# A change to a kernel

A Trainium2 kernel in Tile. Each change is traced through the code before it is run; then its result is given, and at the end why.

## The inputs

From the reference program:

~~~python
kernel_name = 'mk_xattn_seq_d2_seqx_r4_93c8c7'
~~~

The reference program's inputs, by name, type and shape:

~~~text
x: float32 [4, 512, 320]
ctx_768: float32 [4, 1601, 192]
L0_xattn_n1_g: float32 [320]
L0_xattn_n1_b: float32 [320]
L0_xattn_q1: float32 [320, 320]
L0_xattn_k1: float32 [320, 320]
L0_xattn_v1: float32 [320, 320]
L0_xattn_o1_w: float32 [320, 320]
L0_xattn_o1_b: float32 [320]
L0_xattn_n2_g: float32 [320]
L0_xattn_n2_b: float32 [320]
L0_xattn_q2: float32 [320, 320]
L0_xattn_k2: float32 [192, 320]
L0_xattn_v2: float32 [192, 320]
L0_xattn_o2_w: float32 [320, 320]
L0_xattn_o2_b: float32 [320]
L0_xattn_n3_g: float32 [320]
L0_xattn_n3_b: float32 [320]
L0_xattn_ff_w1: float32 [320, 2560]
L0_xattn_ff_b1: float32 [2560]
L0_xattn_ff_w2: float32 [1280, 320]
L0_xattn_ff_b2: float32 [320]
L1_xattn_n1_g: float32 [320]
L1_xattn_n1_b: float32 [320]
L1_xattn_q1: float32 [320, 320]
L1_xattn_k1: float32 [320, 320]
L1_xattn_v1: float32 [320, 320]
L1_xattn_o1_w: float32 [320, 320]
L1_xattn_o1_b: float32 [320]
L1_xattn_n2_g: float32 [320]
L1_xattn_n2_b: float32 [320]
L1_xattn_q2: float32 [320, 320]
L1_xattn_k2: float32 [192, 320]
L1_xattn_v2: float32 [192, 320]
L1_xattn_o2_w: float32 [320, 320]
L1_xattn_o2_b: float32 [320]
L1_xattn_n3_g: float32 [320]
L1_xattn_n3_b: float32 [320]
L1_xattn_ff_w1: float32 [320, 2560]
L1_xattn_ff_b1: float32 [2560]
L1_xattn_ff_w2: float32 [1280, 320]
L1_xattn_ff_b2: float32 [320]
~~~

## The kernel

This version passes the check below. Parts that the changes do not touch are left out, as marked.

~~~python
from collections import deque
from contextlib import ExitStack
import concourse.bass as bass
import concourse.tile as tile
from concourse import mybir
from concourse.masks import make_identity
from concourse._compat import with_exitstack
F32 = mybir.dt.float32
F32R = mybir.dt.float32r
I32 = mybir.dt.int32
AF = mybir.ActivationFunctionType
ALU = mybir.AluOpType
AX = mybir.AxisListType
PSUM = bass.MemoryType.PSUM
B, N, D = 4, 512, 320
# ... lines 16 to 20 left out
P = 128
NQ = N // P
# ... lines 23 to 50 left out
def slices(n, k):
    out, at = [], 0
    for i in range(k):
        w = n // k + (i < n % k)
        out.append((at, w))
# ... lines 56 to 59 left out
def kernel_body(ctx: ExitStack, tc: tile.TileContext, x, context, ws, out):
    nc = tc.nc
    dma = nc.sync.dma_start
    const = ctx.enter_context(tc.tile_pool(name="const", bufs=1))
    wpool = ctx.enter_context(tc.tile_pool(name="weights", bufs=1))
    one = ctx.enter_context(tc.tile_pool(name="one", bufs=1))
    two = ctx.enter_context(tc.tile_pool(name="two", bufs=2))
    three = ctx.enter_context(tc.tile_pool(name="three", bufs=3))
    shared = ctx.enter_context(tc.tile_pool(name="shared", bufs=1))
    prs = ctx.enter_context(tc.tile_pool(name="prs", bufs=9))
# ... lines 70 to 72 left out
    ident = const.tile([P, P], F32, name="ident")
    make_identity(nc, ident)
# ... lines 75 to 82 left out
    nmax = [const.tile([P, HG, 3, NQ], F32, name=f"nmax{i}") for i in range(2)]
# ... lines 84 to 88 left out
    fill = prs.tile([P, N], F32, tag="pr", name="fill")
    nc.vector.memset(fill, 1.0)
    room = {"turn": 0, "first": 0}
    def take_rooms(l):
# ... lines 93 to 103 left out
        room["in"] = [part(2 * CTX).rearrange("p (c d) -> p c d", d=CTX) for _ in range(2)]
        room["turned"] = [part(2 * CTX).rearrange("p (k w) -> p k w", k=KB) for _ in range(2)]
# ... lines 106 to 115 left out
    xs = [const.tile([P, NQ, D], F32, name=f"x{b}") for b in range(B)]
    loaded = {}
    def load_x(b):
        src = x[b].rearrange("(c p) d -> p c d", p=P)
        def part(t):
            dma(out=xs[b][:, t], in_=src[:, t])
            loaded[b] = clock["round"] if t == NQ - 1 else 1 << 30
        return [lambda t=t: part(t) for t in range(NQ)]
# ... lines 124 to 136 left out
    def now(fs):
        for f in fs:
            f()
# ... lines 140 to 151 left out
    def load_bias(l, i):
        if i > 2:
            l, i = l + 1, i - 3
        if l < L:
            load_row(brow[(3 * l + i) % 2], ws[l][("o1_b", "o2_b", "ff_b2")[i]])
# ... lines 157 to 202 left out
    def load_first(l, cols):
        n = 2 * FF // 5
        return [
# ... lines 206 to 209 left out
            for k, at, _ in FK
            for c in (i * n for i in cols)
        ]
    class Unit:
        def __init__(self, l, kind, b, g):
            self.l, self.kind, self.b, self.g = l, kind, b, g
            self.cross = kind == "cross"
            self.rows_of = None
            self.nkeys = S2 if self.cross else N
# ... lines 219 to 221 left out
            self.open = 4 if self.cross else 2
# ... lines 223 to 228 left out
            self.steps = 2 * self.nch if kind != "ff" else 2 * NHC + NQ
# ... lines 230 to 235 left out
        def kT(self):
            return kbuf[(1, 0, 2)[self.m % 3] if self.cross else 2 * (self.m % 4 == 3)]
        @property
        def q(self):
            if not self.cross and self.m % 4 == 3:
                return kbuf[2][:, N : 3 * N].rearrange("p (e n) -> p e n", e=2)
            return qbuf[3 if self.early else self.m % 3 if self.cross else self.m % 4]
        def queries(self, rows, e, t=None):
            if not self.cross:
                return self.q[rows, e, :] if t is None else self.q[rows, e, t * P : (t + 1) * P]
            q = self.q.rearrange("p d n -> p (d n)").rearrange("p (i d n) -> p d i n", i=2, d=2)
            return q[rows, e] if t is None else q[rows, e, t // 2, t % 2 * P : (t % 2 + 1) * P]
        def places(self):
            if self.cross:
# ... lines 250 to 253 left out
        def is_free(self, what):
            owned = self.cross or self.m % 4 == 3
# ... lines 256 to 260 left out
    units = []
    for l in range(L):
        for kind in ("self", "cross"):
            for b in range(B):
                for g in range(G):
                    units.append(Unit(l, kind, b, g))
        for b in range(B):
            units.append(Unit(l, "ff", b, 0))
    at = 0
    for i, u in enumerate(units):
# ... lines 271 to 273 left out
    attn = [u for u in units if u.kind != "ff"]
    for i, u in enumerate(attn):
        u.n = i
        u.before = attn[i - 1] if i else None
        u.m = (i % (2 * B * G)) % (B * G)
        u.early = u.cross and u.m == 0
        u.k0 = 0 if u.cross or u.m % 4 == 3 else u.m % 4 * N
# ... lines 281 to 284 left out
    chains = {n: deque() for n in ("divide", "project", "norm", "scale", "context", "early", "proj", "values")}
    clock = {"round": 0, "credit": 0.0, "lights": 0, "tiles": None, "ff": False}
    ALIKE = ("project", "early", "proj", "values")
    LIGHT = 0.01
    stage = [0] * B
    start = {"on": True}
# ... lines 291 to 295 left out
    def bank(name):
        i = min(range(NB), key=lambda i: bank_free[i])
        assert bank_free[i] < HELD, name
        t = psum.tile([P, 512], F32, tag=f"bank{i}", name=name)
        bank_of[id(t)] = [i, t, bank_free[i], 0.0]
        bank_free[i] = HELD
        return t
# ... lines 303 to 306 left out
    def busy(engine, us, *tiles):
        expect[engine] = max([expect[engine]] + [bank_of[id(t)][3] + 0.05 for t in tiles]) + us
        for t in tiles:
            bank_free[bank_of[id(t)][0]] = expect[engine] + 0.09
    def warm(n):
        ps = bank("wps")
        for _ in range(n):
            nc.tensor.matmul(ps[:, : 4 * P], lhsT=ident, rhs=fill, start=True, stop=True)
        written(0.86 * n, ps)
        busy("act", 0.0, ps)
    def yes():
        return True
    def add(chain, cost, f, due, ready=yes, soon=yes):
        chains[chain].append((cost if isinstance(cost, tuple) else (cost,), due, ready, soon, f))
    def late_by(n):
        if clock["tiles"] is None or sum(chains[n][0][0]) < 0.1:
            return 0
        return 0 if (n in ALIKE) == clock["tiles"] else 3
    def pick():
        heads = [
            (q[0][1] + late_by(n), n)
            for n, q in chains.items()
            if q and q[0][2]() and q[0][3]() and (q[0][0][0] != LIGHT or clock["lights"])
        ]
        return min(heads)[1] if heads else None
    def run(chain):
        costs, _, ready, _, f = chains[chain].popleft()
        assert ready(), chain
        f()
        clock["credit"] -= sum(costs)
    def pace():
        todo = []
        for q in chains.values():
            due = 1 << 30
            for costs, d, *_ in reversed(q):
                due = min(due, d)
                todo.append((due, sum(costs)))
        most = total = 0.0
        for due, cost in sorted(todo):
            total += cost
            most = max(most, total / max(1, due - clock["round"]))
        return most
    def next_cost():
        name = pick()
        return None if name is None else sum(chains[name][0][0])
    def tick():
        clock["round"] += 1
        clock["credit"] = max(-2.0, min(4.0, clock["credit"] + pace()))
    def steps(beside, lights=1):
        tick()
        clock["lights"] = lights
        clock["tiles"] = True if beside is None else None
        done = 0
        while True:
            name = pick()
            if name is None:
                break
            cost = sum(chains[name][0][0])
            if cost >= 0.1:
                share = (2.2, 1.1) if beside else (9.0, 9.0) if beside is False else (0.5, 0.75, 1.5)
                least = cost * share[done] if done < len(share) else 3.0
                if clock["credit"] < (3.0 if beside is False else least):
                    break
                done += 1
                if clock["tiles"] is not None:
                    clock["tiles"] = name in ALIKE
            run(name)
            if cost == LIGHT:
                clock["lights"] -= 1
        clock["tiles"] = None
        carry()
    def until(test, name):
# ... lines 379 to 396 stand in the diff
        eng.tensor_tensor(y, y, z, ALU.mult)
    hn_used = []
    EARLIER = 14
    LANDS = (4, 2)
    bands = deque()
    readers = []
    def may_overwrite():
        return len(readers) < 2 or readers[-2]()
    def add_norm(l, b, i, put, done, due):
        xb = xs[b]
        s = {}
        alone = i == 2 and b > 0 or i == 0
        def stats(t):
            if t == 0:
                hn_used.append(b)
                s["mv"] = two.tile([P, NQ, 2], F32, tag="mv", name="mv")
            st = three.tile([P, 6], F32, tag="st6", name="st6")
            nc.vector.bn_stats(st, xb[:, t, :])
            nc.vector.bn_aggr(s["mv"][:, t, :], st)
# ... lines 416 to 425 stand in the diff
                s["turned"] = one.tile([P, DB, NQ, SLOT], F32, tag="hturned", name="hturned")
            s["hn"] = one.tile([P, D], F32, tag="hn", name="hn")
            (nc.vector if alone else nc.gpsimd).tensor_scalar(
                s["hn"], xb[:, t, :], s["mv"][:, t, 0:1], s["rstd"][:, t : t + 1], ALU.subtract, ALU.mult,
            )
            if alone:
                busy("dve", 0.4)
            s["round"] = clock["round"]
        def blocks(t):
            nc.vector.transpose(s["turned"][:, :, t, :], s["hn"])
            busy("dve", 0.45)
            s["round"] = clock["round"]
        def place():
            s["hT"] = two.tile([P, 3, N], F32, tag="hT", name="hT")
            readers.append(done)
        def move(part, band):
            k, k0, n, to = part
            dma(
                out=s["hT"][to : to + n, k, band * P : (band + 1) * P],
                in_=s["turned"][band * SLOT : (band + 1) * SLOT, k0 : k0 + n // SLOT].rearrange("p k t w -> p k (t w)"),
            )
            if band == P // SLOT - 1:
                moved[k] = clock["round"]
            left[0] -= 1
            if not left[0]:
                hn_used.remove(b)
        def spread():
            place()
            for part in parts:
                for band in range(P // SLOT):
                    bands.append((clock["round"] + 1, lambda part=part, band=band: move(part, band)))
        def affine(k, n):
            nc.gpsimd.tensor_scalar(
                s["hT"][:n, k], s["hT"][:n, k], lng[i][:n, k : k + 1], lnb[i][:n, k : k + 1], ALU.mult, ALU.add,
            )
            s["scaled"] = clock["round"]
        def biased(t):
            nc.gpsimd.tensor_tensor(xb[:, t, :], xb[:, t, :], brow[(3 * l + i) % 2], ALU.add)
        def plain(t):
            if t == 0:
# ... lines 466 to 472 stand in the diff
                )
            if start["on"]:
                busy("dve", 0.45)
            s["round"] = clock["round"]
        def turn(k, at, n):
# ... lines 478 to 485 stand in the diff
            src = ps[:n].rearrange("p (t i w) -> p t i w", t=NQ, w=SLOT)
            if start["on"] and k == 1:
                nc.vector.tensor_scalar(to, src, lng[i][:n, k : k + 1], lnb[i][:n, k : k + 1], ALU.mult, ALU.add)
            else:
                nc.scalar.activation(to, src, AF.Identity, bias=lnb[i][:n, k : k + 1], scale=lng[i][:n, k : k + 1])
            if k == 2:
                for t in range(NQ):
                    biased(t)
                hn_used.remove(b)
                put(s["hT"])
        first = i == 0 and (l == 0 or b > 1) or i == 1 and b == 0
        ahead = 0 if first or i == 2 and b else EARLIER
        parts = [(0, 0, P, 0), (1, 4, 96, 0), (2, 7, 96, 0)]
        if i == 2:
            parts = [(0, 0, P, 0), (1, 4, P, 0), (2, 8, REST, 0), (2, 8, REST, REST)]
        sooner = 4 if first and not start["on"] else 0
        left, moved = [len(parts) * P // SLOT], {}
        def later(n, key="round"):
            return lambda: clock["round"] >= s[key] + n
        def together(f):
            return [lambda ts=ts: [f(t) for t in ts] for ts in (((0, 1), (2, 3)) if i == 2 and b else ((0,), (1,), (2,), (3,)))]
        for t, f in enumerate(together(stats)):
            add(
                "norm", LIGHT, f, due - ahead - 22 - sooner + t,
                (lambda: stage[b] == 3 * l + i and not hn_used and b in loaded) if t == 0 else yes,
                (lambda: b == 0 or clock["round"] >= loaded[b] + 5) if t == 0 else yes,
            )
        for step in range(2):
            add(
                "norm", 0.0 if step else LIGHT, lambda step=step: root(step), due - ahead - 18 - sooner + step, yes,
                (lambda: clock["round"] > s["round"]) if step else yes,
            )
        if first:
            for t in range(NQ):
                add("norm", LIGHT if start["on"] else 0.0, lambda t=t: plain(t), due - 13 - sooner + t, yes, later(1))
            for k, at, n in HK:
                add(
                    "norm", 0.58, lambda k=k, at=at, n=n: turn(k, at, n), due - 6 + 2 * k,
                    may_overwrite if k == 0 else yes, later(1 if k or start["on"] else 4),
                )
            return
        if alone:
            for t, f in enumerate(together(lambda t: (normalise(t), blocks(t)))):
                add("norm", LIGHT, f, due - ahead - 13 + t, yes, yes if t else later(1))
        else:
            for t in range(NQ):
                add("norm", 0.0, lambda t=t: normalise(t), due - ahead - 17 + 3 * t, yes, later(1))
                add("norm", LIGHT, lambda t=t: blocks(t), due - ahead - 15 + 3 * t, yes, later(2))
        add("norm", 0.0, spread, due - ahead - 6, may_overwrite, later(1))
        def there(k):
            return lambda: k in moved and (k < 2 or not left[0])
        def landed(k):
            return lambda: clock["round"] >= moved[k] + LANDS[i == 2 and b > 0] and clock["round"] > s.get("scaled", 0)
        for k, n in enumerate((P, P, P) if i == 2 else (P, 96, 96)):
            add("scale", 0.0, lambda k=k, n=n: affine(k, n), due - 6 + k, there(k), landed(k))
        add("scale", 0.0, lambda: put(s["hT"]), due - 2, yes, later(1, "scaled"))
        for t in range(NQ):
            add(
                "scale", 0.0, lambda t=t: (biased(t), s.update(scaled=clock["round"])), due - 2 + t, yes,
                later(1, "scaled"),
            )
    def until_normed(test):
        while not test():
            if chains["scale"] and chains["scale"][0][2]():
                run("scale")
            elif bands:
                bands.popleft()[1]()
            else:
                run("norm")
    CGRP = [(c0, min(2, NC2 - c0)) for c0 in range(0, NC2, 2)]
    ctx_in = {}
    def load_context(b, i):
# ... lines 558 to 575 left out
    def add_turned(b, due, gap):
        s = {}
        def turn(i):
            c0, n = CGRP[i]
            t, _ = ctx_in.pop((b, i))
            s[i] = room["turned"][i % 2]
            for c in range(n):
                nc.vector.transpose(s[i][:, :, c * 32 : (c + 1) * 32], t[:, c, :])
                busy("dve", 0.3)
# ... lines 585 to 590 left out
        for i in range(len(CGRP)):
            at = due - gap * (len(CGRP) - i)
            add("context", LIGHT, lambda i=i: turn(i), at, yes, lambda i=i: clock["round"] >= ctx_in[b, i][1] + 4)
            add("context", 0.0, lambda i=i: save(i), at + 1, yes, lambda: clock["round"] >= s["round"] + 1)
    def add_context(b, put, due, free):
        s = {}
        def load(k):
            if k == 0:
                s["cT"] = room["context"][b % 2]
            for i, (at, w) in enumerate(BANDS):
                dma(
                    out=s["cT"][:, k, at : at + w],
                    in_=saved[b][i * 32 : (i + 1) * 32, k * 3 : (k + 1) * 3, :w],
                )
            s["round"] = clock["round"]
        def later(n):
            return lambda: clock["round"] >= s["round"] + n
        for k in range(2):
            add("context", 0.0, lambda k=k: load(k), due - 14 + 2 * k, free if k == 0 else yes, later(2) if k else yes)
        add("context", 0.0, lambda: put(s), due - 2, yes, later(5))
    def lead(u):
        if u.i == 0:
            return 0
        return units[u.i - (AHEAD - 1 if u.early else 2 if u.m == 0 else 1)].start
# ... lines 615 to 620 left out
    def carry():
        room = 4
        for _, what, u in sorted(movers):
# ... lines 624 to 638 left out
    def add_proj(u):
        chain = "early" if u.early else "proj"
        due = lead(u) - (9 if u.cross else 24)
        keys_due = due - 10 if u.cross else due
        first = units[u.i - u.g]
        if u.g == 0:
            def done_with(v):
                return v.made["kv"] == G and v.vmade[1] == v.nch
            if u.cross and not u.early:
                def free():
                    return u.b < 2 or done_with(units[u.i - 2 * G])
# ... lines 650 to 653 left out
            def hold():
                until_normed(lambda: "h" in u.own)
                u.hT = u.own["h"]
                if not u.cross:
                    u.kvT = u.own["h"]
            if u.cross:
                add(chain, 0.0, hold_context, keys_due - 2, yes, lambda: "kv" in u.own)
            else:
                add(chain, 0.0, hold, due - 4, yes, lambda: "h" in u.own)
        def staged(w):
            users.append(u)
            return two.tile([P, 2 * N], F32, tag="halves", name="halves")[:, : 2 * w].rearrange("p (d n) -> p d n", d=2)
        def move(of, pairs, may, gap=0):
            def f():
                pending[of] -= 1
                u.moving[of] = clock["round"]
                for to, src in pairs():
                    queue = nc.sync
                    if start["on"]:
                        queue = (nc.sync, nc.scalar)[room["first"] % 2]
                        room["first"] += 1
                    queue.dma_start(out=to.bitcast(F32), in_=src)
                u.open -= 1
                if not u.open:
                    u.when = -9 if start["on"] else clock["round"]
            pending[of] += 1
            u.moves[of].append((f, may, gap))
            u.moving[of] = clock["round"]
            if (u.i, of, u) not in movers:
                movers.append((u.i, of, u))
        def staging_free():
            return len(users) < 2 or not users[-2].moves["q"] and (start["on"] or clock["round"] >= users[-2].moving["q"] + 4)
# ... lines 686 to 691 left out
        def both(part):
            w = N // 2
            at = part * w
            ps = bank("qkps")
            written(1.4, ps)
            busy("act", 0.4, ps)
            for k, _, n in HK:
# ... lines 699 to 728 left out
        def queries():
            w = N // 2
            ps = bank("qps")
            written(1.41, ps)
            busy("act", 0.33, ps)
            for k, _, n in HK:
# ... lines 735 to 752 left out
        def keys_of_context(part):
            at, w = KCUT[part]
            ps = bank("kps")
# ... lines 756 to 780 left out
        if not u.cross:
            for part in range(2):
                add(chain, (0.46,) * 3, lambda part=part: both(part), due - 2 + 2 * part, lambda part=part: part or staging_free())
        else:
            for part, (_, w) in enumerate(KCUT):
                add(
                    chain, 0.05 + w * 8 / 2400, lambda part=part: keys_of_context(part),
                    keys_due - 2 * (len(KCUT) - 1 - part), lambda part=part: part or keys_free(),
                )
            if u.g == 0:
                add(chain, 0.0, hold, due - (6 if u.g == 0 and not u.early else 4), yes, lambda: "h" in u.own)
            add(chain, (0.477,) * 3, queries, due - (4 if u.g == 0 and not u.early else 2), staging_free)
    def taken(to, part, ps, us):
        if False:
            nc.vector.tensor_copy(to, part)
            busy("dve", us, ps)
        else:
            nc.scalar.copy(to, part)
            busy("act", us, ps)
    def add_values(u):
        parts_k = CK if u.cross else HK
        wv = wv2 if u.cross else wv1
        def values(i, c):
            h0, h1 = PARTS[i]
            w = (h1 - h0) * DH
            ps = bank("vps")
# ... lines 807 to 809 left out
            for k, _, n in parts_k:
# ... lines 811 to 820 left out
        for i, g in enumerate((0, 2)):
            user = attn[u.n - (4, 1)[i]] if u.n else None
            w = (PARTS[i][1] - PARTS[i][0]) * DH
            def free(c, user=user):
                return u.kvT is not None and (user is None or user.valued > min(c, user.nch - 1))
            for c in range(u.nch):
                add(
                    "values", 0.05 + w / 600 * len(parts_k), lambda i=i, c=c: values(i, c),
                    units[u.i + g].start + 2 * c, lambda c=c, free=free: free(c),
                )
    def max_pairs(u):
        spans = [(at, min(512, u.nkeys - at)) for at in range(0, u.nkeys, 512)]
        if u.cross:
# ... lines 834 to 837 left out
        u.pm = two.tile([P, NQ, HG, ns], F32, tag="pm", name="pm") if ns > 1 else None
        def one_tile(j, t, s):
# ... lines 840 to 850 left out
            def reduce():
                nc.vector.tensor_reduce(to, own[0][:, :w], AX.X, ALU.max)
                busy("dve", 0.065 + w * 0.00104, *own)
            return (j,), [lambda e=e: product(e) for e in range(2)], reduce, own, lambda: own.append(bank("sps"))
        def rest_tiles(heads):
            at, n = spans[-1]
            w = n + n % 2
            pss = []
            def product(t):
                for e in range(2):
                    for j, ps in zip(heads, pss):
                        nc.tensor.matmul(
                            ps[:, t * w : (t + 1) * w],
                            lhsT=u.queries(slice(j * SLOT, (j + 1) * SLOT), e, t),
                            rhs=u.kT[j * SLOT : (j + 1) * SLOT, at : at + w],
                            start=(e == 0),
                            stop=(e == 1),
                        )
            def reduce():
                for j, ps in zip(heads, pss):
                    nc.vector.tensor_reduce(
                        u.pm[:, :, j, ns - 1], ps[:, : NQ * w].rearrange("p (t w) -> p t w", w=w)[:, :, :n], AX.X, ALU.max,
                    )
                    busy("dve", 0.6, ps)
            return heads, [lambda t=t: (product(t), product(t + 1)) for t in range(0, NQ, 2)], reduce, pss, lambda: pss.extend(bank("sps") for _ in heads)
        def entry(*tiles):
            return [lambda x=x: one_tile(*x) for x in tiles]
        if not u.cross:
            return [
                deque((False, entry((a, t, 0), (b, t, 0))) for t in range(NQ))
                for a, b in ((2, 3), (0, 1))
            ]
        out = []
        for first, (a, b) in enumerate(((2, 3), (0, 1))):
            wide = {j: deque((j, t, s) for s in range(2) for t in range(NQ)) for j in (a, b)}
            slim = {j: deque((j, t, 2) for t in range(NQ)) for j in (a, b)}
            q = deque()
            turn = 0
            for i in range(13):
                if i == 12:
                    q.append((False, [lambda a=a, b=b: rest_tiles((a, b))]))
                elif i % 2 == first or i > 7:
                    j, k = ((a, b), (b, a))[turn % 2]
                    turn += 1
                    q.append((True, entry(slim[j].popleft(), wide[k].popleft())))
                else:
                    q.append((False, entry(wide[a].popleft(), wide[b].popleft())))
            assert not any(wide.values()) and not any(slim.values())
            out.append(q)
        return out
    def max_reduce(u):
        if u.pm is not None:
            nc.vector.tensor_reduce(
                u.nm[:, :, 0, :].rearrange("p j t -> p t j"), u.pm, AX.X, ALU.max,
            )
            busy("dve", 0.25)
    def max_end(u):
        top, high, low = (u.nm[:, :, i, :] for i in range(3))
        nc.vector.tensor_reduce(
            high.bitcast(F32R), top.rearrange("p j (t o) -> p j t o", o=1), AX.X, ALU.max, negate=True
        )
        nc.vector.tensor_reduce(
            low, u.nm[:, :, 0:2, :].rearrange("p j e t -> p j t e"), AX.X, ALU.add, negate=True
        )
        turned = two.tile([P, SLOT], F32, tag="turned", name="turned")
        nc.vector.transpose(turned.rearrange("p (j c) -> p j c", j=HG), u.nm[:, :, 1:3, :].rearrange("p j e t -> p j (e t)"))
        busy("dve", 0.6)
        slots = u.rows.bitcast(F32).rearrange("(g s) n -> s g n", s=DH)[0].rearrange("g (t r) -> g t r", t=NQ)
# ... lines 919 to 925 stand in the diff
            errands.appendleft((clock["round"] + 1, yes, rows))
        else:
            rows()
    def add_finish(u):
        when = [clock["round"]]
        def since(i, n):
            return lambda: len(when) > i and clock["round"] >= when[i] + n
        def turn():
            way = o_way[u.b % 2]
            dma(out=way[:, u.g * HG : (u.g + 1) * HG].rearrange("s j n -> j s n"), in_=u.o)
            if u.g == G - 1:
                held["written"] += 1
                errands.append((clock["round"] + 3, yes, sums))
        def sums():
            den = two.tile([P, N], F32, tag="rT", name="den")[:, : H * N // P]
            dma(out=den, in_=o_way[u.b % 2][DH].rearrange("h n -> (h n)").rearrange("(p c) -> p c", p=P))
            when.append(clock["round"])
            def invert():
                nc.vector.reciprocal(den, den)
                busy("dve", 0.75)
                when.append(clock["round"])
            def save():
                dma(out=r_way[u.b % 2].rearrange("h n -> (h n)").rearrange("(p c) -> p c", p=P), in_=den)
                errands.append((clock["round"] + 3, lambda: held["open"] < 1, read))
            add("divide", LIGHT, invert, r - 20, yes, since(1, 3))
            add("divide", 0.0, save, r - 20, yes, since(2, 1))
        def read():
            held["read"] += 1
            held["open"] += 1
            aT = one.tile([P, 3, N], F32, tag="aT", name="aT")
            way, part = o_way[u.b % 2], {}
            def load(k, at, n):
                heads = slice(at // DH, (at + n) // DH)
                part[k] = two.tile([P, N], F32, tag="rT", name="rT")
                dma(out=aT[:n, k, :], in_=way[:DH, heads])
                dma(
                    out=part[k][:n],
                    in_=r_way[u.b % 2][heads].rearrange("(o j) n -> o j n", o=1).to_broadcast([DH, n // DH, N]),
                )
                when.append(clock["round"])
            def divide(k, n):
                nc.gpsimd.tensor_tensor(aT[:n, k, :], aT[:n, k, :], part[k][:n], ALU.mult)
            for k, at, n in DK[:2]:
                load(k, at, n)
# ... lines 970 to 976 stand in the diff
            cols = slice(part * D // 2, (part + 1) * D // 2)
            ps = bank("ops")
            written(0.93, ps)
            busy("dve", 0.3, ps)
            for k, at, n in DK:
                for f, m in tiles_of(P):
                    nc.tensor.matmul(
                        ps[f : f + m, : D // 2],
                        lhsT=aT[:n, k, f * NQ + t * SLOT : f * NQ + t * SLOT + m],
                        rhs=wo[:n, k, cols],
                        start=(k == 0),
                        stop=(k == 2),
                    )
            nc.vector.tensor_tensor(xs[u.b][:, t, cols], ps[:, : D // 2], xs[u.b][:, t, cols], ALU.add)
        def end(aT):
            now = clock["round"]
            for t in range(NQ):
                for part in range(2):
                    add(
                        "project", (0.317,) * 3, lambda t=t, part=part: project(aT, t, part),
                        now + 2 + u.nch * t + u.nch // 2 * part, yes, lambda: clock["round"] >= now + 1,
                    )
            add("project", 0.0, done, now + 2 + u.nch * NQ)
        def done():
            held["open"] -= 1
            after(u)
        r = when[0]
        add("divide", 0.0, turn, r - 20, lambda: u.g or held["written"] < held["read"] + 2, since(0, 2))
    late = []
    def flush():
        for f in late:
            f()
        late.clear()
    def round_of(products):
        free = [0] * HG
        slots = {}
        for rows, passes, then, tiles, take in [f() for f in products]:
            at = max(free[j] for j in rows)
            for i, p in enumerate(passes):
                slots.setdefault(at + i, []).append((p, None if i else take, then if i == len(passes) - 1 else None, tiles))
            for j in rows:
                free[j] = at + len(passes)
        expect["pe"] += 0.11
        for at in sorted(slots):
            for _, take, _, tiles in slots[at]:
                if take:
                    take()
                    expect["pe"] = max([expect["pe"]] + [bank_of[id(t)][2] + 0.05 for t in tiles])
            expect["pe"] += 0.228
            for p, _, then, tiles in slots[at]:
                p()
                if then:
                    for t in tiles:
                        bank_of[id(t)][3] = expect["pe"] + 0.17
            for _, _, then, _ in slots[at]:
                if then:
                    then()
        expect["pe"] += 0.1
    def main(u, give, nxt):
        pr, raised = {}, {}
        for todo in [e for e in errands if e[2] is u.rows_of]:
            errands.remove(todo)
            todo[2]()
        def score(c, j):
# ... lines 1041 to 1051 left out
            def exponential():
# ... lines 1053 to 1055 left out
                busy("act", 0.515, *own)
                raised[c] = expect["act"]
            return (j,), [lambda e=e: product(e) for e in range(3)], exponential, own, lambda: own.append(bank("st"))
        last = nxt is None or nxt.kind == "ff"
        def values(c):
            r = min(P, u.nkeys - c * P)
            if u.g in (0, 2):
                until(lambda: units[u.i - u.g].vmade[u.g // 2] > c, "values")
            ps = bank("av")
# ... lines 1065 to 1076 left out
            busy("dve" if last else "act", 0.52, ps)
# ... lines 1078 to 1088 left out
        for c in range(u.nch):
# ... lines 1090 to 1093 left out
            else:
                halves = []
                for odd in range(2):
# ... lines 1097 to 1100 left out
                    halves.append((not slim, [lambda j=j: score(c, j) for j in ((2, 3) if odd else (0, 1))] + pair))
                round_of([f for _, half in sorted(halves, key=lambda h: h[0]) for f in half])
            u.scored = c + 1
            if extra and u.cross:
                round_of(extra[0])
            flush()
            late.append(lambda c=c: values(c))
            if extra and not u.cross:
                round_of(extra[0])
            if last and c == u.nch - 1:
                for _ in range(4):
                    begin(units[u.i + 1])
            steps(None, 1 if extra or c == u.nch - 1 else 2)
            for i, e in enumerate(extra[1:]):
                if i and next_cost() is not None:
                    run(pick())
# ... lines 1117 to 1123 left out
    norms = deque(u for u in units if u.g == 0)
    def add_norms(i):
        while norms and norms[0].i <= i + ((1 if norms[0].b else 3) if norms[0].kind == "ff" else AHEAD + 1 if norms[0].early else 8):
# ... lines 1127 to 1129 left out
            else:
                def done(u=u):
                    return u.made["q"] == G and (u.cross or u.made["k"] == G and u.vmade[1] == u.nch)
                due = lead(u) - ((10 if u.early else 12) if u.cross else 28)
                add_norm(u.l, u.b, int(u.cross), lambda t, u=u: u.own.update(h=t), done, due)
    def natural(tokens):
        return tokens.rearrange("p (i t w) -> p t i w", t=NQ, w=SLOT)
# ... lines 1137 to 1146 left out
    def begin(u):
# ... lines 1148 to 1150 left out
        if k == 0:
            until_normed(lambda: u.hT is not None)
            begun.append(bank("fps"))
        else:
            begun.append(begun[-1])
        first_layer(u, ORDER[0], i, k, begun[-1], k == 0, False)
        written(0.86, begun[-1])
    def ff_main(u, give, nxt):
        done = 0
        def beside(room, n):
# ... lines 1161 to 1165 left out
            if done == u.steps - 1 and nxt is not None and nxt.kind != "ff":
# ... lines 1167 to 1169 left out
            for _ in range(n - 1):
# ... lines 1171 to 1194 left out
        def gate(c, pss):
# ... lines 1196 to 1198 left out
            busy("act", 0.6, pss[1])
            busy("dve", 0.66, pss[0])
        def banks():
            return [[bank("fps") for _ in range(2)] for _ in range(2)]
        pss = None
        for j, c in enumerate(ORDER):
            ahead = pss is not None
            some = []
            if not ahead:
# ... lines 1208 to 1210 left out
                pss = [some, [bank("fps") for _ in range(2)]] if some else banks()
# ... lines 1212 to 1224 left out
        ff_read.append(u)
        for t in range(NQ):
            ps = bank("yps")
# ... lines 1228 to 1237 left out
            busy("dve", 0.45, ps)
# ... lines 1239 to 1244 left out
    def before(u):
        if u.kind == "cross" and u.g == 1 and u.b + 1 < B or u.kind == "self" and u.m == EARLY - 3:
            b = u.b + 1 if u.cross else 0
            if u.l == 0:
                load_context(b, 0)
                load_context(b, 1)
                if u.cross:
# ... lines 1252 to 1254 left out
        if u.kind == "cross" and u.m == B * G - 1:
            take_weights()
            loads.extend(load_first(u.l, (0, 1, 3)) + load_ff(u.l)[2])
        if u.kind == "cross" and u.m == B * G - 3:
            take_rests()
            small, rests, _ = load_ff(u.l)
            loads.extend(small + rests)
        if u.kind == "cross" and u.m == B * G - 2:
            loads.extend(load_first(u.l, (4, 2)))
        if u.kind == "self" and u.m == EARLY - 1 and u.l == 0:
            add_turned(0, units[u.i + 1].start + 22, 2)
        if u.kind == "self" and u.m == EARLY:
            add_context(0, lambda s: units[u.i - u.m + B * G].own.update(kv=s["cT"]), u.start + 36, yes)
    def after(u):
        stage[u.b] += 1
        if u.b == B - 1:
            load_bias(u.l, ("self", "cross", "ff").index(u.kind) + 2)
            if u.kind == "self":
                loads.extend(load_out(u.l, "o2_w"))
            if u.kind == "cross" and u.l + 1 < L:
# ... lines 1275 to 1282 left out
    def at_hand(v):
        return v.when is not None and clock["round"] >= v.when + 4
    def at_once(v):
        chain = "early" if v.early else "proj"
        while not v.keyed:
            if not chains[chain][0][2]():
                for w in attn:
                    for todo in w.moves.values():
                        while todo and todo[0][1]():
                            todo.popleft()[0]()
            run(chain)
        for todo in v.moves.values():
            while todo:
                assert todo[0][1]()
                todo.popleft()[0]()
    def giver(u):
        ahead, coming = [], []
        for v in units[u.i + 1 : u.i + AHEAD + 1]:
            if v.kind == "ff":
                break
            coming.append(v)
            if v.i <= u.i + 2 or v.early:
                ahead.append(v)
                if v.pairs is None:
                    v.pairs = max_pairs(v)
        owed = 0.0
        last = clock["round"]
        def give(h, alone=False):
            nonlocal owed, last
            rounds = []
            went = clock["round"] - last if alone else 1
            last = clock["round"]
            total = 0
            most = 0.0
            urgent = None
            for v in coming:
                if v not in ahead:
                    total += v.steps
                    continue
                total += left(v)
                rest = v.start - (7 if alone else 4) - clock["round"]
                if rest > 0:
                    most = max(most, (total - rest * (not alone)) / (2 * rest))
                if left(v) and (rest == 1 or alone and rest < 1):
                    urgent = urgent or v
                    owed = max(owed, 1.0 if alone and rest > -4 else (left(v) + 1) // 2)
            owed += most * went if total else 0.0
            while owed >= 1.0 and any(left(v) for v in ahead) and not (alone and rounds and rest > -4):
                hand = [v for v in ahead if left(v) and all(v.pairs) and at_hand(v)]
                if not hand and ahead[0].start - 4 - clock["round"] > 1:
                    break
                v = hand[0] if hand else next(v for v in ahead if left(v))
                if u.kind == "self" and ahead[-1].early and urgent is None:
                    v = ahead[-1]
                    if v not in hand:
                        break
                at_once(v)
                rounds.append([f for q in v.pairs if q for f in q.popleft()[1]])
                owed -= 1.0
            owed = min(owed, 2.0)
            for v in ahead:
                mine = v.pairs[h % 2]
                if mine and not alone and at_hand(v):
                    return mine.popleft(), rounds
            return (False, []), rounds
        return give
# ... lines 1349 to 1389 stand in the diff
        add_proj(u)
    for i, u in enumerate(units):
        nxt = units[i + 1] if i + 1 < len(units) else None
        before(u)
        if u.kind == "ff":
            flush()
            now(loads)
            loads.clear()
            until_normed(lambda: u.hT is not None)
        clock["ff"] = u.kind == "ff"
        add_norms(i)
        for k in (3, SOON, AHEAD):
            v = units[i + k] if i + k < len(units) else None
            if v is not None and v.kind != "ff" and k == (SOON if not v.cross else AHEAD if v.early else 3):
                add_proj(v)
                if v.g == 0:
                    add_values(v)
        (ff_main if u.kind == "ff" else main)(u, giver(u), nxt)
_INS = ["x", "ctx_768"] + [f"L{l}_xattn_{n}" for l in range(L) for n in NAMES]
def kernel(**inputs):
    import numpy as _np
    import concourse.bacc as _bacc
    import concourse.tile as _tile
    from concourse import mybir as _mybir
    from concourse.bass_utils import run_bass_kernel_spmd as _run
    nc = _bacc.Bacc("TRN2", target_bir_lowering=False, num_devices=1)
    arrays, args = {}, {}
    for name in _INS:
        a = _np.ascontiguousarray(inputs[name])
        arrays[f"in_{name}_dram"] = a
        args[name] = nc.dram_tensor(
            f"in_{name}_dram", a.shape, _mybir.dt.from_np(a.dtype), kind="ExternalInput"
        ).ap()
    y = nc.dram_tensor("out_0_dram", (B, N, D), F32, kind="ExternalOutput").ap()
    ws = [{n: args[f"L{l}_xattn_{n}"] for n in NAMES} for l in range(L)]
    with _tile.TileContext(nc) as tc:
        kernel_body(tc, args["x"], args["ctx_768"], ws, y)
    r = _run(nc, [arrays], core_ids=[0])
    return r.results[0]["out_0_dram"]
~~~

## The check

Each version is built for the chip and then run in the instruction-level simulator with its race detector on. The run must end, and the outputs must be finite and agree with the reference within bounds. A version can fail by a data race, a semaphore race, a deadlock, NaN or inf, wrong values, a read of memory that it has not written, or a refusal by the build. The simulator fills memory that was never written with NaN and refuses most reads of bytes that still belong to an earlier tile. Tile gives a tile its slot at its first write; tiles of one tag take their slots in the order in which the code first writes them, while other ready work may be reordered; a deadlock over slots is found when the kernel is built.

## Change 1, to the kernel above

~~~diff
--- before.py
+++ after.py
@@ -379,18 +379,18 @@
         while not test():
             assert chains[name], name
             run(name)
-    def guess_root(var):
+    def guess_root(var, b):
         a, h, y, z = (two.tile([P, NQ], F32, tag=f"root{i}", name=f"root{i}") for i in range(4))
         nc.vector.tensor_scalar(a, var, EPS, None, ALU.add)
         nc.vector.tensor_scalar(
             z.bitcast(I32), a.bitcast(I32), 1, None, ALU.logical_shift_right
         )
         nc.vector.tensor_scalar(y.bitcast(I32), z.bitcast(I32), -1, 0x5F3759DF, ALU.mult, ALU.add)
-        eng = nc.vector if start["on"] else nc.gpsimd
+        eng = nc.vector if start["on"] and not b else nc.gpsimd
         eng.tensor_scalar(h, a, -0.5, None, ALU.mult)
         return h, y, z
-    def better_root(h, y, z):
-        eng = nc.vector if start["on"] else nc.gpsimd
+    def better_root(h, y, z, b):
+        eng = nc.vector if start["on"] and not b else nc.gpsimd
         eng.tensor_tensor(z, y, y, ALU.mult)
         eng.tensor_tensor(z, z, h, ALU.mult)
         eng.tensor_scalar(z, z, 1.5, None, ALU.add)
@@ -416,10 +416,10 @@
             busy("dve", 0.65)
         def root(step):
             if step == 0:
-                s["root"] = guess_root(s["mv"][:, :, 1])
+                s["root"] = guess_root(s["mv"][:, :, 1], b)
                 s["rstd"] = s["root"][1]
             for _ in range(step + 1):
-                better_root(*s["root"])
+                better_root(*s["root"], b)
             s["round"] = clock["round"]
         def normalise(t):
             if t == 0:
@@ -466,7 +466,7 @@
                 s["hn"] = one.tile([P, DB, NQ, SLOT], F32, tag="hturned", name="hturned").rearrange("p k t w -> p (k t w)")
             for k, at, n in HK:
                 w = n // SLOT
-                (nc.vector if start["on"] else nc.gpsimd).tensor_scalar(
+                (nc.vector if start["on"] and not b else nc.gpsimd).tensor_scalar(
                     s["hn"][:, t * D + at : t * D + at + n].rearrange("p (d k) -> p k d", k=w),
                     xb[:, t, at : at + n].rearrange("p (k d) -> p k d", k=w),
                     s["mv"][:, t, 0:1], s["rstd"][:, t : t + 1], ALU.subtract, ALU.mult,
@@ -478,8 +478,13 @@
             if k == 0:
                 place()
             ps = bank("hps")
+            idle = bank("wps") if start["on"] and k == 0 else None
             for t in range(NQ):
                 nc.tensor.transpose(ps[:n, t * P : (t + 1) * P], s["hn"][:, t * D + at : t * D + at + n], ident)
+                if idle is not None and t + 1 < NQ:
+                    nc.tensor.matmul(idle[:, :P], lhsT=ident, rhs=fill[:, :P], start=True, stop=True)
+            if idle is not None:
+                busy("act", 0.0, idle)
             written(0.5, ps)
             busy("act", 0.7, ps)
             to = s["hT"][:n, k].rearrange("p (i t w) -> p t i w", t=NQ, w=SLOT)
@@ -919,7 +924,7 @@
         def rows():
             for i in range(P // SLOT):
                 part = slice(i * SLOT, (i + 1) * SLOT)
-                queue = (nc.sync, nc.scalar, nc.gpsimd, nc.sync)[i] if start["on"] else nc.sync
+                queue = nc.scalar if start["on"] and i % 2 else nc.sync
                 queue.dma_start(out=slots[:, :, part], in_=turned[part, :])
         if u.cross and u.before.cross:
             u.rows_of = rows
@@ -970,7 +975,7 @@
             first, second, third = DK
             add("divide", 0.0, lambda: divide(0, first[2]), r - 20, yes, since(4, 3))
             add("divide", 0.0, lambda: divide(1, second[2]), r - 20)
-            add("divide", 0.0, lambda: load(*third), r - 20, yes, since(4, 5 if u.l else 7))
+            add("divide", 0.0, lambda: load(*third), r - 20, yes, since(4, 5 if u.l and not u.cross else 7))
             add("divide", 0.0, lambda: divide(2, third[2]), r - 20, yes, since(5, 3))
             add("divide", 0.0, lambda: end(aT), r - 20)
         def project(aT, t, part):
@@ -1349,41 +1354,42 @@
     take_rooms(0)
     now(load_x(0))
     now(load_self(0))
-    load_bias(0, 0)
-    load_bias(0, 1)
-    now(load_x(1))
     add_norms(0)
     add_proj(units[0])
-    warm(5)
+    warm(7)
     until(lambda: not chains["proj"], "proj")
     at_once(units[0])
     add_proj(units[1])
     add_values(units[0])
+    load_bias(0, 0)
+    load_bias(0, 1)
+    now(load_x(1))
     run("proj")
     run("proj")
-    for _ in range(2 * NQ + 2):
-        run("norm")
+    for _ in range(4):
+        run("values")
     at_once(units[1])
     add_proj(units[2])
     first = units[0]
     first.pairs = max_pairs(first)
-    for chain in ("proj", "proj", "values", None):
+    for chain in ("proj", "proj", None, None):
         round_of(first.pairs[0].popleft()[1] + first.pairs[1].popleft()[1])
         if chain:
             run(chain)
-    at_once(units[2])
-    run("values")
     max_reduce(first)
     max_end(first)
+    at_once(units[2])
+    for _ in range(6):
+        run("norm")
     loads.extend(load_x(2))
     for fs in (load_out(0, "o1_w"), load_x(3), load_cross(0)):
         loads.extend(fs)
     second = units[1]
     second.pairs = max_pairs(second)
-    for _ in range(2):
+    for _ in range(1):
         round_of(second.pairs[0].popleft()[1] + second.pairs[1].popleft()[1])
-        run("values")
-        run("values")
+    for _ in range(10-6):
+        run("norm")
     start["on"] = False
     clock["credit"] = 0.0
     for u in units[3:SOON]:
~~~

### Trace

1. The hunks, in order.
- H1: `guess_root` and `better_root` take `b`; the engine is `nc.vector` only when `start["on"] and not b`. Tags `root0` to `root3` in pool `two`, shape [P, 4].
- H2: `root` passes `b` on.
- H3: `plain` moves to GpSimd for b > 0 during the start. It reads `xs[b]`, `mv`, `rstd` and writes tag `hturned`.
- H4: `turn` takes a second bank, `idle`, when k == 0 during the start, with three filler matmuls reading `ident` and `fill`.
- H5: `rows` DMAs use the sync and scalar queues; gpsimd is dropped.
- H6: a pacing constant of `load(*third)`.
- H7: the prologue. `load_bias(0, 0)`, `load_bias(0, 1)` and `load_x(1)` move below `add_values(units[0])`; `warm(7)`; the norm and values runs are reordered. It touches `brow`, `xs[1]`, `loaded` and the chains.

2. H1 and H2: are the operands legal on GpSimd? `h`, `y`, `z`, `a` are SBUF tiles in fp32, and none is in PSUM. All four span partitions 0 to 127, so each Q7 core reads the 16 partitions it wrote itself, and the cross-core warning of the Trainium skill's "GPSIMD Engine Reference" does not apply. VectorE writes `a` and `y`, GpSimd reads them, and Tile adds waits for tracked tiles. Both call sites gain the new argument.

3. H3: `plain` on GpSimd reads and writes SBUF only. Its scalars are `s["mv"][:, t, 0:1]` and `s["rstd"][:, t : t + 1]`, both fp32 [P, 1]. The leftover `busy("dve", 0.45)` feeds only the Python estimate.

4. H4: does `idle` share a bank with `ps`? `bank("hps")` sets `bank_free[i] = HELD` before `bank("wps")` takes the minimum, so `idle` gets another tag. Each filler writes 128 fp32 columns with `start=True, stop=True`, which clears bits only in its own bank. For t = 0, 1, 2 a filler follows the transpose; for t = 3, `t + 1 < NQ` is false. `busy("act", 0.0, idle)` frees the bank. `assert bank_free[i] < HELD` needs two free banks, and NB is in lines left out.

5. H4: does `fill` still own its bytes? It has tag `pr` in a pool of 9 slots. Other users of `prs` are not printed; the score code in `main`, partly left out, runs after `start["on"] = False`, when no filler is traced. `fill` is written by `nc.vector.memset(fill, 1.0)` at the top, so the fillers read written data.

6. H5 and H6. In `rows`, i = 0 to 3 gives sync, scalar, sync, scalar: plain copies with no cast, into disjoint `part` ranges. H6 changes only a `soon` test. The chain order stays `divide(0)`, `divide(1)`, `load(third)`, so the third `rT` tile of two slots is still written after `divide(0)` reads the first.

7. H7: who writes `brow[0]` before its first read? The writer is `load_row(brow[(3 * l + i) % 2], ...)` in `load_bias`, so `load_bias(0, 0)` fills `brow[0]`. The reader is `biased`: `nc.gpsimd.tensor_tensor(xb[:, t, :], xb[:, t, :], brow[(3 * l + i) % 2], ALU.add)`. For l = 0, i = 0, b = 0, `first` is true through `i == 0 and (l == 0 ...)`, so the norm chain holds `turn(k)` for each k of HK. In `turn`, `if k == 2` runs `biased(t)` for t = 0 to 3 and only then `put(s["hT"])`.

8. When is `turn(2)` of batch 0 traced?
- `add_norms(0)` passes `put = lambda t: u.own.update(h=t)`.
- `add_proj(units[0])`, a self unit with g = 0, first queues `hold`.
- `until(lambda: not chains["proj"], "proj")` calls `run` on it. `run` asserts only `ready`, which is `yes`.
- `hold` calls `until_normed(lambda: "h" in u.own)`, which runs the norm chain: 4 `stats`, 2 `root`, 4 `plain`, `turn(0)`, `turn(1)`, `turn(2)`.
- "h" enters `own` only through `put`, after the four `biased` calls.

So all four reads of `brow[0]` are traced inside `until`. In the old order `load_bias(0, 0)` stood above `add_norms(0)`. In the new order it stands four lines below `until`.

9. Does another line write `brow[0]` earlier? From `take_rooms(0)` to `until` the calls that write are `load_x(0)`, `load_self(0)` and `warm(7)`. The allocation of `brow` and the bodies of `load_self` and `load_row` are left out. The printed code has only `load_bias` naming `brow` as a destination, and its other calls, `load_bias(0, 1)` and the one in `after`, run later. Tile records dependencies in trace order, so the later DMA into `brow[0]` is placed behind the four reads as a write after read. `biased(0)` therefore reads bytes that nothing has written, on every schedule.

10. What follows from that read? Unwritten memory holds NaN, so `xs[0][:, t, :]` becomes NaN for t = 0 to 3. `s["hn"]` was formed before the add, so `hT`, the projections and the scores of batch 0 stay finite for now. The NaN persists through `tensor_tensor(xs[u.b][:, t, cols], ps..., xs[u.b][:, t, cols], ALU.add)` into the output. The read of `brow[0]` comes before any NaN result. Tile gives a slot at the first write, so a read traced before any write could also be stopped at the build; the Trainium skill does not say.

11. H7: does the build pass the Python asserts? The norm of batch 1 has 4 + 2 + 4 + 3 = 13 entries. Its first needs `stage[b] == 0`, `not hn_used` and `b in loaded`. `turn(2)` removed batch 0 from `hn_used`, and `now(load_x(1))` sets `loaded[1]` before the six norm runs. Those runs are 6 + 4 = 10, equal to the old `2 * NQ + 2` = 10, ending at `plain(3)`. The turns of batch 1 come later, with `brow[0]` loaded by then.

12. The values runs: old 1 + 1 + 4 = 6, new 4. For unit 0, nkeys = 512 gives 4 chunks if `nch` counts 128 keys; that line is left out. Entries i = 0, c = 0 to 3 need `u.kvT is not None`, set in `hold`, and `user` is None since `u.n` is 0. The rest are pulled in `main`, at the latest by `until(lambda: ... vmade[u.g // 2] > c, "values")`.

13. The max rounds. `first.pairs` holds 4 entries per queue and the loop pops 4, so `max_end(first)` reads a complete `nm`. `second` pops 1 rather than 2 from each queue, and `give` hands out the remaining 3 of each with `popleft`; it also tests `left(v)`, whose body is left out. `at_once(units[2])` now follows `max_end`, after both proj runs, which leaves its moves intact.

14. Weighing. H1 to H6 and steps 11 to 13 close on printed lines, apart from NB and the omitted helpers. Step 9 does not close: `biased` reads `brow[0]` before `load_bias(0, 0)` writes it, and this is certain in trace order. First met is that read of unwritten memory; second is the NaN in `xs[0]` and the output; a refusal at build is possible but rests on nothing printed. The forecast is a failure by a read of memory never written.

Verdict before the run: it reads memory that it has not written, or goes out of bounds (chance of passing: 5 in 100).

### Result

The version read memory that it had not written, or went out of bounds.

~~~text
RuntimeError: Attempt to read data for sbuf tensor brow0_118 (id: 30) accessed memory that's uninitialized
~~~

## Trying a fix

Steps 7 to 9 found this. The message's tensor brow0_118 is `brow[0]`, read by `biased` inside `until` before `load_bias(0, 0)`. A repair can trace that one load ahead of `until`; `load_bias(0, 1)` and `load_x(1)` can stay late, as the change wants.

~~~diff
--- before.py
+++ after.py
@@ -1358,9 +1358,9 @@
     add_proj(units[0])
     warm(7)
+    load_bias(0, 0)
     until(lambda: not chains["proj"], "proj")
     at_once(units[0])
     add_proj(units[1])
     add_values(units[0])
-    load_bias(0, 0)
     load_bias(0, 1)
     now(load_x(1))
~~~

The load into `brow[0]` is now traced before the four `biased` calls of batch 0, so each waits for written bytes. `brow[1]` is first needed by the cross norm, after its load. No allocation or run count changes. What remains is that the stop hid a later fault: a bank shortage with `idle`, an assert in the reordered prologue, or a left-out helper that expects the old order. The printed counts agree, so passing is likely. Chance of passing: 88 in 100.

The patched version passed the check.

The run confirms that the early load removes the read of unwritten bytes and that nothing behind it fails the check; the patched version was not run on a chip. The patch cures the fault. It gives up the delay of one load, `load_bias(0, 0)`. The line could equally stand above `add_norms(0)`, as before the change. The change's other hunks passed together, and no run tested one alone.

## Why change 1 failed

The deciding rule comes from trace order in the code: a read traced before the first write has no producer to wait for, and a later write is only ordered behind it. Before the change, `load_bias(0, 0)` stood above `add_norms(0)`, which protected these lines. A chip would be harmed too (not run): the adds would put leftover SBUF bytes, not the `o1_b` row, into `xs[0]`, which carries the residual to the output.

The trace in hindsight. Steps 7 to 9 decided it, and they hold. Step 9 rested on the left-out bodies of `load_self` and `load_row`; the message confirms that nothing had written the row first. Step 10's doubt about a refusal at build is settled: the simulator stopped at the read. Steps 4, 5, 12 and 13 rested on NB, other `prs` users, `nch` and `left`; the patched version leaves those lines alone and passed, so none of them hid a fault that the check finds.

To carry over. When a load is moved later in a prologue that runs queued work through helpers such as `until` and `until_normed`, follow every closure those helpers run before the new position and list the tiles they read. Each such tile needs its load traced earlier, or the read deferred past the load.
